# A change to a kernel

A Trainium2 kernel in raw Bass. Each change is traced through the code before it is run; then its result is given, and at the end why.

## The inputs

From the reference program:

~~~python
kernel_name = 'mk_gps_d2_gnn_r8_e9a270'
~~~

The reference program's inputs, by name, type and shape:

~~~text
x: float32 [1250, 512]
src: int32 [21250]
dst: int32 [21250]
L0_gnn_Wl1: float32 [512, 512]
L0_gnn_bl1: float32 [512]
L0_gnn_Wr1: float32 [512, 512]
L0_gnn_Wl2: float32 [512, 512]
L0_gnn_bl2: float32 [512]
L0_gnn_Wr2: float32 [512, 512]
L0_mix_Wq: float32 [512, 512]
L0_mix_Wk: float32 [512, 512]
L0_mix_Wv: float32 [512, 512]
L0_mix_W1: float32 [512, 512]
L0_mix_W2: float32 [512, 512]
L0_ffn_Wg: float32 [512, 8]
L0_ffn_bg: float32 [8]
L0_ffn_W1: float32 [8, 512, 256]
L0_ffn_b1: float32 [8, 256]
L0_ffn_W2: float32 [8, 256, 512]
L0_ffn_b2: float32 [8, 512]
L1_gnn_W1: float32 [512, 1024]
L1_gnn_b1: float32 [1024]
L1_gnn_W2: float32 [1024, 512]
L1_gnn_b2: float32 [512]
L1_mix_W_qk: float32 [1024, 512]
L1_ffn_ln_g: float32 [512]
L1_ffn_ln_b: float32 [512]
L1_ffn_Wq: float32 [512, 512]
L1_ffn_Wk: float32 [512, 512]
L1_ffn_Wv: float32 [512, 512]
L1_ffn_Wo: float32 [512, 512]
L1_ffn_qn_g: float32 [64]
L1_ffn_kn_g: float32 [64]
L1_ffn_gate_W: float32 [512, 8]
L1_ffn_gate_b: float32 [8]
L1_ffn_W1: float32 [8, 512, 256]
L1_ffn_b1: float32 [8, 256]
L1_ffn_W2: float32 [8, 256, 512]
L1_ffn_b2: float32 [8, 512]
~~~

## The kernel

This version passes the check below. Parts that the changes do not touch are left out, as marked.

~~~python
from contextlib import ExitStack
import concourse.bass as bass
from concourse import mybir
F32 = mybir.dt.float32
F32R = mybir.dt.float32r
BF16 = mybir.dt.bfloat16
F16 = mybir.dt.float16
I32 = mybir.dt.int32
ALU = mybir.AluOpType
ACT = mybir.ActivationFunctionType
AX_X = mybir.AxisListType.X
N = 1250
D = 512
TILE = 125
NT = N // TILE
FB = D // 128
CH = [(0, 500), (500, 500), (1000, 250)]
E = 8
HID = 256
HEADS, DH = 8, 64
# ... lines 21 to 24 left out
LASTWIN = N - WIN
# ... lines 26 to 29 left out
def build(nc, x, src, dst, L0_gnn_Wl1, L0_gnn_bl1, L0_gnn_Wr1, L0_gnn_Wl2, L0_gnn_bl2, L0_gnn_Wr2,
# ... lines 31 to 37 left out
    with ctx:
        def at(name, shape, dt, offset):
            return nc.alloc_sbuf_tensor_at(name, shape, dt, offset=offset)
# ... lines 41 to 59 left out
        SLOT = 20480
        S = [A0 + 50016 + SLOT * k for k in range(6)]
        WA0 = S[5] + SLOT
        WB0 = WA0 + 16384
        M0 = WB0 + 16384
        CNTB = at("CNTB", [128, N], F32, M0)
        ident = at("ident", [128, 128], F32, M0 + 5024)
        identb = at("identb", [128, 128], BF16, M0 + 5536)
        causal = at("causal", [125, 125], BF16, M0 + 5792)
        m = M0 + 6048
        LNS = [at(f"LNS{r}", [125, 16], F32, m + 64 * r) for r in range(2)]
# ... lines 71 to 79 left out
        xnT = Pair("xnT", [128, FB, N], S[2], SLOT)
# ... lines 81 to 93 left out
        WA = Pair("WA", [128, FB, D], WA0)
        WB = Pair("WB", [128, FB, D], WB0)
        ctxp = Pair("ctx", [128, FB, D], A0)
        kT = [at(f"kT{r}", [128, N], F32, A0 + 16384 + 5024 * r) for r in range(2)]
# ... lines 98 to 103 left out
        AT = at("AT", [125, NT, N], F32R, A0)
        AT32 = at("AT32", [125, NT, N], F32, A0)
# ... lines 106 to 108 left out
        grpI = at("grpI", [GROUPS, N], I32, e0 + 2048)
        srcR = at("srcR", [85, 2, 125], F32, e0 + 7072)
        dstR = at("dstR", [85, 2, 125], F32, e0 + 8096)
        grpR = at("grpR", [GROUPS, N], F32, e0 + 9120)
# ... lines 113 to 120 left out
        iota = at("iota", [125, N], F16, e1)
        iotaw = at("iotaw", [125, WIN], F16, e1 + 2528)
        onesR = at("onesR", [125, 128], F32R, e0 + 2048)
        ohs = [at(f"ohs{r}", [125, N], BF16, e1 + 7808 + 2528 * r) for r in range(NOH)]
# ... lines 125 to 131 left out
        hT = Pair("hT", [128, FB, N], S[4], SLOT)
        inv0 = at("inv0", [128, N], F32, S[4])
        INVB = at("INVB", [128, N], F32, WB0)
        sc = [at(f"sc{r}", [128, 500], F32, WB0 + 5024 + 2016 * r) for r in range(2)]
        xw = [at(f"xw{r}", [125, D], F32, WA0 + 2048 * r) for r in range(WIDE)]
        xnw = [at(f"xnw{r}", [125, D], F32, WA0 + 8192 + 2048 * r) for r in range(2)]
        BIAS = 32
        acc = at("acc", [125, NT, D], F32, S[0])
        hE = [Pair(f"hE{r}", [128, 2, N], S[4 + r], 10016) for r in range(2)]
        W1P = [Pair(f"mW1{r}", [128, FB, HID], (WA0, WB0)[r]) for r in range(2)]
        W2P = [Pair(f"mW2{r}", [128, 2, D], (WA0, WB0)[r] + 8192) for r in range(2)]
# ... lines 143 to 153 left out
        gT = [Pair(f"gT{s}", [E, N], (S[5], A0)[s], 5024) for s in range(2)]
# ... lines 155 to 161 left out
        xq = [at(f"xq{r}", [125, D], F32, S[5] + 16384 + 2048 * r) for r in range(2)]
        q2 = [Pair(f"q2_{r}", [128, FB, QC], S[1] + 8064 * r, 4032) for r in range(2)]
        zT = Pair("zT", [128, FB, N], S[2], SLOT)
        h1T = Pair("h1T", [128, FB, N], S[1], lo_at=S[5])
        y3 = Pair("y3", [125, NT, D], S[4], lo_at=S[0])
        xg = [at(f"xg{r}", [125, D], F32, (S[1], S[1] + 2048, S[1] + 16384, S[1] + 18432)[r]) for r in range(WIDE)]
        xnA = [at(f"xnA{r}", [125, D], F32, S[1] + 4096 + 2048 * r) for r in range(2)]
        xnB = [at(f"xnB{r}", [125, D], F32, S[1] + 8192 + 2048 * r) for r in range(2)]
        b2B = at("b2B", [125, D], F32, S[1] + 12288)
        gt_ = at("gt", [125, D], F32, S[1] + 14336)
        hxT = Pair("hxT", [128, FB, N], S[2], SLOT)
        QA = at("QA", [128, HEADS, N], F32R, A0)
        QA32 = AsF32(QA)
        KA = at("KA", [128, HEADS, N], F32R, S[0])
        KA32 = AsF32(KA)
        KLO = at("KLO", [128, FB, N], F32R, S[4])
        V32 = at("V32", [125, NT, D], F32, S[5])
        V = Pair("V", [125, NT, D], S[2], SLOT)
        sqr = [at(f"sqr{r}", [125, D], F32, A0 + 40000 + 2048 * r) for r in range(2)]
# ... lines 181 to 190 stand in the diff
        negm = at("negm", [125, NT, 2], F32, XA + 9344)
        ones64 = at("ones64", [125, DH], F32, XA + 9440)
        maskall = at("maskall", [125, 125], BF16, XA + 9696)
        OT32 = at("OT32", [128, FB, N], F32, S[5])
        OT = at("OT", [128, FB, 2, N], F32R, A0)
        yT = Pair("yT", [128, FB, N], S[2], SLOT)
        def dram(name, shape):
            return nc.dram_tensor(name, shape, F32, kind="Internal").ap()
        torch_w = {"Wl1": L0_gnn_Wl1, "Wr1": L0_gnn_Wr1, "Wl2": L0_gnn_Wl2, "Wr2": L0_gnn_Wr2,
                   "Wqk0": L1_mix_W_qk[0:D, :], "Wqk1": L1_mix_W_qk[D:2 * D, :]}
        WT = {k: dram("WT_" + k, (D, D)) for k in torch_w}
        xa = dram("x_mixed", (N, D))
        xb = dram("x_r2", (N, D))
        xc = dram("x_one", (N, D))
        xd = dram("x_two", (N, D))
        xe = dram("x_mix1", (N, D))
        xf = dram("x_three", (N, D))
        def sem(name):
            return ctx.enter_context(nc.semaphore(name))
        filled = [sem(f"filled{b}") for b in range(BANKS)]
        drained = [sem(f"drained{b}") for b in range(BANKS)]
        hi_done = sem("hi_done")
        dve_step, act_step, pool_step = sem("dve_step"), sem("act_step"), sem("pool_step")
# ... lines 214 to 238 left out
        moe_in = [sem("moe0_in"), sem("moe1_in")]
        iota_ready = sem("iota_ready")
        wg_hi, wg_ready = sem("wg_hi"), sem("wg_ready")
        lg_less, lg_exp, gate_ready = sem("lg_less"), sem("lg_exp"), sem("gate_ready")
        hid_done, hid_hi, hid_ready = sem("hid_done"), sem("hid_hi"), sem("hid_ready")
        w_in = [[sem(f"w{m + 1}_in{r}") for m in range(2)] for r in range(2)]
        w_hi = [sem(f"w{m + 1}_hi") for m in range(2)]
        w_ready = [sem(f"w{m + 1}_ready") for m in range(2)]
        bias_placed = sem("bias_placed")
        x2_sum, xn2_lo = sem("x2_sum"), sem("xn2_lo")
        k_min, k_exped, k_hi, k_ready, k_used = (sem(n) for n in ("k_min", "k_exped", "k_hi", "k_ready", "k_used"))
        q_min, q_exped, q_hi, q_ready = (sem(n) for n in ("q_min", "q_exped", "q_hi", "q_ready"))
        kacc_done, self_loops = sem("kacc_done"), sem("self_loops")
        xs_whole, xs_scaled, xs_hi, xs_ready = (sem(n) for n in ("xs_whole", "xs_scaled", "xs_hi", "xs_ready"))
        z_hi, z_ready = sem("z_hi"), sem("z_ready")
        h1_hi, h1_ready = sem("h1_hi"), sem("h1_ready")
        y3_hi, y3_ready = sem("y3_hi"), sem("y3_ready")
        b2_in, x3_sum = sem("b2_in"), sem("x3_sum")
        hx_hi, hx_ready = sem("hx_hi"), sem("hx_ready")
        v_hi, v_ready = sem("v_hi"), sem("v_ready")
# ... lines 259 to 264 stand in the diff
        place, uses = {}, [0] * BANKS
        def plan(key, bank_):
            uses[bank_] += 1
            assert key not in place
            place[key] = (bank_, uses[bank_])
        ring_at = [0]
        def plan_ring(keys, ring=tuple(range(BANKS))):
            for key in keys:
                plan(key, ring[ring_at[0] % len(ring)])
                ring_at[0] += 1
        WORK = [("wt", w, ib) for w in ("k", "2") for ib in range(FB)] + [("vec",)]
        WORK += [("mi", b) for b in range(FB)] + [("g", b) for b in range(FB)]
        WORK += [("wt", "q", ib) for ib in range(FB)]
        def work_after(i):
            return WORK[2 * i:2 * i + 2] if i < NT - 1 else WORK[2 * i:]
        for i in range(NT):
            plan_ring([("xt", 0, i)] + work_after(i))
        for b in range(FB + 1):
            if b == 0:
                plan_ring([("k", 0, c) for c in range(3)])
# ... lines 285 to 355 left out
        NQ = N // QC
# ... lines 357 to 369 left out
                plan_ring([("xt", 4, i - 2)])
            if i >= 3:
                plan_ring([("pv", i - 3)])
        HX = [(f, c) for f in range(FB) for c in range(3)]
        PIECES = [(a, i, q) for i in range(NT) for a in range(2) for q in range(i // 4 + 1)]
        def piece_width(i, q):
            return min(4, i + 1 - 4 * q) * TILE
        def pieces_of(i):
            return [("mx", 0, *p) for p in PIECES if p[1] == i]
        def max_work(b):
            return [("mx", b, *p) for p in PIECES] + [("mt", b, c) for c in range(3)]
        for w in ("q", "k"):
            for i in range(NT + 1):
                if i < NT:
                    plan_ring([("p" + w, i)])
                if i >= 1:
                    plan_ring([("t" + w, i - 1)])
                if w == "k" and i >= 3:
                    plan_ring(pieces_of(i - 3))
        plan_ring(pieces_of(NT - 2) + pieces_of(NT - 1) + [("mt", 0, c) for c in range(3)])
# ... lines 390 to 395 stand in the diff
        def valid(c, j):
            o, w = CH[c]
            return (2 * TILE if TILE * j - o >= 2 * TILE else 0), w
        def chunk_after(g):
            if g >= LAG:
                b, c, a, j = STEPS[g - LAG]
                if a == 1 and j == last_key(c):
                    return (b, c)
            return None
        ring_at[0] = 0
        ov_no = [0]
        between = []
        for g in range(len(STEPS) + LAG):
            if g < len(STEPS):
                plan(("sT", g), g % 3)
                if g % PER_PAIR == 0 and STEPS[g][0] + 1 < FB:
                    between = max_work(STEPS[g][0] + 1)
            if g >= LAG:
                b, c, a, j = STEPS[g - LAG]
                if j == 0:
# ... lines 416 to 425 left out
        def bank(key):
            return PS[:, place[key][0], :]
        def completed(eng, key, later=0):
            b, n = place[key]
            eng.wait_ge(filled[b], later + n)
        def carried(eng, key, later=0):
            b, n = place[key]
            eng.wait_ge(drained[b], later + n)
        def drain(ins, key):
            ins.then_inc(drained[place[key][0]], 1)
        def natural(w):
            return w.rearrange("(b p) n -> p b n", p=128)
        def row(v, parts=TILE):
            return v.rearrange("(a n) -> a n", a=1).broadcast_to((parts, v.shape[0]))
# ... lines 440 to 464 left out
        act_his, dve_los = [], []
        block = ctx.enter_context(nc.Block())
        @block.sync
        def _(sp):
# ... lines 469 to 474 left out
            def load_vectors():
# ... lines 476 to 481 left out
                for name, v in (("qn_g", L1_ffn_qn_g), ("kn_g", L1_ffn_kn_g)):
                    for h in range(2):
                        sp.dma_start(vecs[COL[name]:COL[name] + 1, h * DH:(h + 1) * DH],
# ... lines 485 to 513 left out
            for i in range(NT + 1):
# ... lines 515 to 523 left out
                if i >= 1:
                    carried(sp, ("mo", i - 1))
                    sp.dma_start(xav[i - 1], xt_[(i - 1) % 2][:]).then_inc(x_out[(i - 1) % 2], 16)
                    for _, name, ib in torch_after(i - 1):
                        if ib == FB - 1:
                            store_transpose(names.index(name))
# ... lines 530 to 541 left out
            def load_transposed(name):
                n = names.index(name)
# ... lines 544 to 631 left out
            completed(sp, ("sT", 2 * PER_PAIR - 1))
# ... lines 633 to 646 left out
        def _(pool):
            steps = [0]
            def link(ins):
                steps[0] += 1
                ins.then_inc(pool_step, 1)
                pool.wait_ge(pool_step, steps[0])
            link(pool.memset(ident[:], 0.0))
            pool.affine_select(out=ident[:], in_=ident[:], compare_op=ALU.not_equal, fill=1.0, base=0,
# ... lines 655 to 661 left out
            link(pool.tensor_copy(identb[:], ident[:]))
            def rounded(pair):
                was = pair.lo32[:]
                none = zero[0:was.shape[0], 0:1].broadcast_to((was.shape[0], was.shape[1] * was.shape[2]))\
# ... lines 666 to 677 left out
            link(pool.iota(iota[:], pattern=[[1, N]], base=0, channel_multiplier=0,
# ... lines 679 to 693 left out
            def split_gate_weights(s):
                pool.wait_ge(moe_in[s], 48)
                for n, pair in enumerate((WgP[s], b2P[s])):
# ... lines 697 to 727 left out
                    x_plus_acc(0, i + 2)
                pool.wait_ge(ln_hi, NT + i + 1)
                pool.tensor_tensor(xn2.lo[:, i, :], xnm[i % 2][:], xn2.hi32[:, i, :], ALU.subtract)\
                    .then_inc(xn2_lo, 1)
            split("Wqk1")
            pool.wait_ge(xn2_lo, NT)
            completed(pool, ("xt", 2, NT - 1))
            for i in range(NT - WIDE, NT):
                x_stored(pool, ("xm0", i))
            pool.memset(kacc[:], 0.0).then_inc(kacc_done, 1)
            for i in range(NT):
                if i == 1:
                    split("Wqk0")
                carried(pool, ("k2", i))
                pool.wait_ge(kacc_done, i + 1)
                pool.tensor_tensor(kacc[:], kacc[:], kx[i % 3][:], ALU.add).then_inc(kacc_done, 1)
            completed(pool, ("kv", FB - 1))
            for i in range(NT):
                pool.tensor_tensor(xn2.lo32[:, i, :], xn2.hi32[:, i, :], xn2.lo[:, i, :].bitcast(F32), ALU.add)\
                    .then_inc(xs_whole, 1)
# ... lines 748 to 753 stand in the diff
                pool.wait_ge(v_hi, i + 1)
                pool.tensor_tensor(V.lo[:, i, :], V32[:, i, :], V.hi32[:, i, :], ALU.subtract).then_inc(v_ready, 1)
            wo_work = [(part, kb) for kb in range(FB) for part in ("hi", "lo")]
            def split_wo(n):
                part, kb = wo_work[n]
                if part == "hi":
                    pool.wait_ge(wo_in, 16)
                    pool.tensor_tensor(Wo.hi[:, kb, :], Wo.lo32[:, kb, :], zero[:, 0:1].broadcast_to((128, D)),
                                       ALU.add).then_inc(wo_hi, 1)
                else:
                    pool.wait_ge(wo_hi, kb + 1)
                    pool.tensor_tensor(Wo.lo[:, kb, :], Wo.lo32[:, kb, :], Wo.hi32[:, kb, :], ALU.subtract)\
                        .then_inc(wo_ready, 1)
            for g, (b, c, a, j) in enumerate(STEPS):
                carried(pool, ("sT", g))
                off, w = valid(c, j)
                if j == 0:
                    if (b, c) != (0, 0):
                        completed(pool, ("ss", *((b, c - 1) if c else (b - 1, 2))))
                    pool.tensor_tensor(sacc[a][:, 0:w], P[g % NP][:, 0:w], zero[0:TILE, 0:1].broadcast_to((TILE, w)),
                                       ALU.add).then_inc(p_added, 1)
                else:
                    pool.wait_ge(p_added, g)
                    pool.tensor_tensor(sacc[a][:, off:w], sacc[a][:, off:w], P[g % NP][:, off:w], ALU.add)\
# ... lines 778 to 785 left out
        def _(act):
            def hi(key, dst_, src_):
                completed(act, key)
                act_his.append(key)
                act.activation(dst_, src_, ACT.Copy).then_inc(hi_done, 1)
            def ln_sqrt(s, i):
                n = lnno[(s, i)]
                st = LNS[n % 2]
                act.wait_ge(ln_var, n + 1)
                act.activation(st[:, 9:10], st[:, 8:9], ACT.Sqrt).then_inc(ln_std, 1)
# ... lines 796 to 799 left out
            def work_hi(key):
# ... lines 801 to 803 left out
                elif key[0] == "mi":
                    b = key[1]
                    act.wait_ge(mi_sum, b + 1)
                    act.activation(MI.hi[:, b, :], MI.lo32[:, b, :], ACT.Copy).then_inc(mi_hi, 1)
# ... lines 808 to 810 left out
            for i in range(NT + 1):
                if i + 1 < NT:
                    ln_sqrt(0, i + 1)
                if i < NT:
                    act.wait_ge(ln_xnf, i + 1)
                    act.activation(xn.hi[:, i, :], xnf[i % 2][:], ACT.Copy).then_inc(ln_hi, 1)
# ... lines 817 to 820 left out
            def k_exp(b):
# ... lines 822 to 825 left out
                for c, (o, w) in enumerate(CH):
# ... lines 827 to 830 left out
            for b in range(FB + 1):
                if b + 1 < FB:
                    k_exp(b + 1)
                if b < FB:
# ... lines 835 to 842 left out
                    drain(act.activation(c1f[:], bank(("c1", b)), ACT.Copy), ("c1", b))
                    hi(("c1t", b), c1[b % 2].hi[:], bank(("c1t", b)).rearrange("p (c d) -> p c d", c=FB))
                if b > 0:
                    carried(act, ("cx", b - 1))
                    act.activation(ctxp.hi[:, b - 1, :], cxt[:], ACT.Copy).then_inc(cx_hi, 1)
# ... lines 848 to 855 left out
            for i in range(NT):
                if i + 1 < NT:
                    q_exp(i + 1)
                for key in torch_after(i):
                    _, name, ib = key
                    n = names.index(name)
# ... lines 862 to 864 left out
                    drain(act.activation(wout[n % 2][:, ib, :], bank(key), ACT.Copy), key)
# ... lines 866 to 904 left out
            for f in range(FB):
                for c, (o, w) in enumerate(CH):
# ... lines 907 to 911 left out
            for f in range(FB):
                for c, (o, w) in enumerate(CH):
# ... lines 914 to 926 left out
            def acc_starts(s):
                for c, (o, w) in enumerate(CH):
                    hi(("gt", s, c), gT[s].hi[:, o:o + w], bank(("gt", s, c))[0:E, 0:w])
                for i in range(NT):
                    key = ("ac", s, i)
                    completed(act, key)
                    drain(act.activation(acc[:, i, :], bank(key)[0:TILE, :], ACT.Copy), key)
            def hidden(s, e, e_, later, func):
                act.wait_ge(bias_placed, e_ + (E * s + 1))
                for f in range(2):
                    if f == 1 and e == 0:
                        gate_exp(s)
                    for c, (o, w) in enumerate(CH):
# ... lines 940 to 953 left out
            for i in range(NT + 1):
                if i + 1 < NT:
                    ln_sqrt(2, i + 1)
                if i < NT:
                    act.wait_ge(ln_xnf, lnno[(2, i)] + 1)
                    act.activation(xn2.hi[:, i, :], xnm[i % 2][:], ACT.Copy).then_inc(ln_hi, 1)
                if i >= 1:
                    ln_T_hi(2, i - 1, xnT)
            for i in range(NT):
# ... lines 963 to 967 left out
                act.activation(kp[i % 2].hi[:], kx[i % 3][:], ACT.Copy).then_inc(k_hi, 1)
# ... lines 969 to 975 left out
            def q_his(g, f):
                carried(act, ("q2", g, f))
                act.activation(q2[g % 2].hi[:, f, :], q2[g % 2].lo32[:, f, :], ACT.Copy).then_inc(q_hi, 1)
            for g in range(NQ):
# ... lines 980 to 984 left out
                for i in (2 * g, 2 * g + 1):
                    act.wait_ge(xs_scaled, i + 1)
                    act.activation(xn2.hi[:, i, :], xn2.lo32[:, i, :], ACT.Copy).then_inc(xs_hi, 1)
            for n, (f, c) in enumerate(HX):
                o, w = CH[c]
                carried(act, ("z", f, c))
                act.activation(zT.hi[:, f, o:o + w], zT.lo32[:, f, o:o + w], ACT.Copy).then_inc(z_hi, 1)
            x_stored(act, ("xq", NT - 2))
            x_stored(act, ("xq", NT - 1))
            for hf in range(2):
                for f, c in HX:
                    o, w = CH[c]
# ... lines 997 to 1002 left out
                    act.activation(h1T.hi[:, f, o:o + w], h1T.lo32[:, f, o:o + w], ACT.Copy).then_inc(h1_hi, 1)
                for i in range(NT):
                    key = ("yy", hf, i)
                    if hf == 0:
                        completed(act, key)
                        drain(act.activation(y3.lo32[:, i, :], bank(key)[0:TILE, :], ACT.Copy,
                                             scale=dinc[:, i:i + 1]), key)
                    else:
                        carried(act, key)
                        act.activation(y3.hi[:, i, :], y3.lo32[:, i, :], ACT.Copy).then_inc(y3_hi, 1)
            def gained(i):
                key = ("xt", 4, i)
                completed(act, key)
                sl = slice(i * TILE, (i + 1) * TILE)
# ... lines 1017 to 1022 left out
                act.activation(hxT.hi[:, :, sl], hxT.lo32[:, :, sl], ACT.Copy).then_inc(hx_hi, 1)
            def v_out(i):
                completed(act, ("pv", i))
                drain(act.activation(V32[:, i, :], bank(("pv", i))[0:TILE, :], ACT.Copy), ("pv", i))
# ... lines 1027 to 1047 left out
            even, odd = slice(0, HEADS, 2), slice(1, HEADS, 2)
            up, down = slice(0, DH), slice(DH, 2 * DH)
            def transposed(w, i):
                return bank(("t" + w, i))[:, 0:FB * TILE].rearrange("p (b n) -> p b n", b=FB)
            for s, (w, dst_, gain) in enumerate((("q", QA, "qn_g"), ("k", KA, "kn_g"))):
                g_ = ccol[:, COL[gain]:COL[gain] + 1]
                squares(s, w, 0)
                roots(s, 0)
                for i in range(NT):
                    if i + 1 < NT:
                        squares(s, w, i + 1)
                        roots(s, i + 1)
                    key = ("t" + w, i)
                    sl = slice(i * TILE, (i + 1) * TILE)
                    completed(act, key)
                    t_ = transposed(w, i)
                    act.activation(dst_[up, even, sl], t_[up], ACT.Copy, scale=g_[up])
                    act_his.append(key)
                    act.activation(dst_[down, odd, sl], t_[down], ACT.Copy, scale=g_[down]).then_inc(hi_done, 1)
                    if w == "k":
                        act.wait_ge(hi_done, len(act_his))
                        act.activation(KA[down, even, sl], KA32[up, even, sl], ACT.Copy)
                        act.activation(KA[up, odd, sl], KA32[down, odd, sl], ACT.Copy).then_inc(k_twice, 1)
            def used_by_v(eng, g):
                b, c, a, j = STEPS[g]
                if j == last_key(c):
# ... lines 1074 to 1089 stand in the diff
                drain(act.activation(P[g % NP][:, off:w], bank(key)[0:TILE, off:w], ACT.Exp), key)
                carried(act, key)
                if g >= NPT:
                    used_by_v(act, g - NPT)
                act.activation(PT[g % NPT].hi[:, off:w], P[g % NP][:, off:w], ACT.Copy).then_inc(p_hi, 1)
                if (b, c) != (0, 0) and (a, j) == (1, 1):
                    out_hi(3 * b + c - 1)
            out_hi(len(CHUNKS) - 1)
            for f, c in WO:
                o, w = CH[c]
                hi(("wo", f, c), yT.hi[:, f, o:o + w], bank(("wo", f, c))[:, 0:w])
            hiddens(1, ACT.Gelu_apprx_tanh)
        @block.vector
        def _(dve):
            steps = [0]
            def link(ins):
                steps[0] += 1
                ins.then_inc(dve_step, 1)
                dve.wait_ge(dve_step, steps[0])
            def lo(key, dst_, src_, hi_):
                dve_los.append(key)
                dve.wait_ge(hi_done, len(dve_los))
                drain(dve.tensor_tensor(dst_, src_, hi_, ALU.subtract), key)
            def ln_stats(s, i, x_):
                n = lnno[(s, i)]
                st = LNS[n % 2]
                if n >= 2:
                    dve.wait_ge(ln_xnf, n - 1)
                link(dve.bn_stats(st[:, 0:6], x_))
                link(dve.bn_aggr(st[:, 6:8], st[:, 0:6]))
                dve.tensor_scalar(st[:, 8:9], st[:, 7:8], EPS, None, ALU.add).then_inc(ln_var, 1)
            def ln_norm(s, i, x_, xnf_):
                n = lnno[(s, i)]
                st = LNS[n % 2]
                dve.wait_ge(ln_std, n + 1)
                link(dve.reciprocal(st[:, 10:11], st[:, 9:10]))
                dve.tensor_scalar(xnf_, x_, st[:, 6:7], st[:, 10:11], ALU.subtract, ALU.mult).then_inc(ln_xnf, 1)
            def ln_T_lo(s, i, T):
                key = ("xt", s, i)
                sl = slice(i * TILE, (i + 1) * TILE)
                lo(key, T.lo[:, :, sl], bank(key)[:, 0:FB * TILE].rearrange("p (b n) -> p b n", b=FB), T.hi32[:, :, sl])
            def work_lo(key):
# ... lines 1132 to 1138 left out
                elif key[0] == "mi":
# ... lines 1140 to 1143 left out
                    sl = slice(b * 128, (b + 1) * 128)
                    dve.tensor_tensor(MI.lo32[:, b, sl], MI.lo32[:, b, sl], ident[:], ALU.add).then_inc(mi_sum, 1)
# ... lines 1146 to 1168 left out
            def k_maxs(b):
                o_ = 8 * (b % 2)
                for c, (o, w) in enumerate(CH):
# ... lines 1172 to 1214 left out
            def edge_rows():
# ... lines 1216 to 1221 left out
                for a in range(2):
                    dve.tensor_scalar(gD[:, a * GROUPS:(a + 1) * GROUPS], ident[0:GROUPS, 0:GROUPS], gst[:, a:a + 1],
                                      None, ALU.mult).then_inc(idx_f, 1)
            def edge_windows():
# ... lines 1226 to 1248 left out
                dve.tensor_tensor(rel[:].rearrange("p (g t) -> p g t", g=GROUPS),
                                  wB[:, 0:GROUPS].rearrange("p (g a) -> p g a", a=1).broadcast_to((TILE, GROUPS, GT)),
# ... lines 1251 to 1288 left out
            def add_group(g, half, w):
# ... lines 1290 to 1292 left out
                ps = PS[0:TILE, 3 * half:3 * half + 3, :].rearrange("p b (j w) -> p (b j) w", w=WIN)[:, 0:NT, :]
# ... lines 1294 to 1307 left out
            with dve.Else():
# ... lines 1309 to 1324 left out
                dve.tensor_copy(AT32[:, :, LASTWIN:N],
                                PS[0:TILE, 0:3, :].rearrange("p b (j w) -> p (b j) w", w=WIN)[:, 0:NT, :])\
                    .then_inc(all_taken, 1)
            for c, (o, w) in enumerate(CH):
# ... lines 1329 to 1348 left out
            for f in range(FB):
                for c, (o, w) in enumerate(CH):
# ... lines 1351 to 1385 left out
            def over(a):
                return a.rearrange("p (t a) -> p t a", a=1).broadcast_to((TILE, NT, E))
            def logits_less_max(s):
                bias_to_place(s, 0, 0)
                bias_to_place(s, 1, 1)
                for c, (o, w) in enumerate(CH):
# ... lines 1392 to 1397 left out
                bg_ = bgB[s][:].rearrange("p (a e) -> p a e", a=1).broadcast_to((TILE, NT, E))
# ... lines 1399 to 1407 left out
            def gate_transposed(s):
                for c, (o, w) in enumerate(CH):
# ... lines 1410 to 1415 left out
            def hidden_parts(s, e, e_, later):
                h = hE[e % 2]
                for n, (f, c) in enumerate([(f, c) for f in range(2) for c in range(3)]):
                    o, w = CH[c]
# ... lines 1420 to 1449 left out
            io_ = iota8[:].rearrange("p (a e) -> p a e", a=1).broadcast_to((TILE, NT, E))
# ... lines 1451 to 1477 left out
            with dve.If(fit == 1):
                for j in range(NT):
                    sl = slice(j * TILE, (j + 1) * TILE)
                    ins = dve.tensor_tensor(AT[:, j, sl], AT[:, j, sl].bitcast(F32), ident[0:TILE, 0:TILE], ALU.add)
                ins.then_inc(self_loops, 1)
            with dve.Else():
                for j in range(NT):
                    sl = slice(j * TILE, (j + 1) * TILE)
                    ins = dve.tensor_tensor(AT32[:, j, sl], AT32[:, j, sl], ident[0:TILE, 0:TILE], ALU.add)
# ... lines 1487 to 1552 left out
            for n, (f, c) in enumerate(HX):
                o, w = CH[c]
# ... lines 1555 to 1560 left out
            for hf in range(2):
                for n, (f, c) in enumerate(HX):
                    o, w = CH[c]
# ... lines 1564 to 1577 left out
            def hx_lo(i):
                sl = slice(i * TILE, (i + 1) * TILE)
# ... lines 1580 to 1607 left out
            def unit_sums(s, i):
# ... lines 1609 to 1614 left out
                dve.tensor_scalar(cols[0:TILE, c:c + 8], cols[0:TILE, c:c + 8], 1e-12, (1.0, 1.0 / DH)[s], ALU.add,
                                  ALU.mult).then_inc(unit_sum, 1)
            def unit_norm(s, w, i):
# ... lines 1618 to 1624 left out
                    completed(dve, ("tq", NT - 2 + i))
                drain(dve.tensor_tensor(unit[i % 2][:].rearrange("p (h d) -> p h d", h=HEADS),
                                        bank(("p" + w, i))[0:TILE, :].rearrange("p (h d) -> p h d", h=HEADS),
                                        r.rearrange("p (h a) -> p h a", a=1).broadcast_to((TILE, HEADS, DH)),
                                        ALU.mult), ("p" + w, i))
            def max_part(key):
                b = key[1]
                if key[0] == "mx":
                    _, b, a, i, q = key
                    completed(dve, key)
                    ins = dve.tensor_reduce(chmax[:, a, i, q:q + 1], bank(key)[0:TILE, 0:piece_width(i, q)], AX_X,
                                            ALU.max)
                    drain(ins, key)
                    if key == ("mx", b, *PIECES[-1]):
                        carried(dve, key)
                        if b > 0:
                            completed(dve, ("mt", b - 1, 2))
                        dve.tensor_reduce(negm[:].rearrange("p t a -> p a t"), chmax[:], AX_X, ALU.max,
                                          negate=True).then_inc(max_found, 1)
                else:
# ... lines 1645 to 1653 stand in the diff
            dve.memset(chmax[:], -3e38).then_inc(att_ready, 1)
            for s, (w, gain) in enumerate((("q", "qn_g"), ("k", "kn_g"))):
                g_ = ccol[:, COL[gain]:COL[gain] + 1]
                unit_sums(s, 0)
                unit_norm(s, w, 0)
                for i in range(NT):
                    if i + 1 < NT:
                        unit_sums(s, i + 1)
                        unit_norm(s, w, i + 1)
                    key = ("t" + w, i)
                    sl = slice(i * TILE, (i + 1) * TILE)
                    t_ = bank(key)[:, 0:FB * TILE].rearrange("p (b n) -> p b n", b=FB)
                    dve_los.append(key)
                    dve.wait_ge(hi_done, len(dve_los))
                    if w == "q":
                        outs = (QA[down, even, sl], QA[up, odd, sl])
                        ins = (QA32[up, even, sl], QA32[down, odd, sl])
                    else:
                        outs = (KLO[up, :, sl], KLO[down, :, sl])
                        ins = (KA32[up, even, sl], KA32[down, odd, sl])
                    for a in range(2):
                        half = (up, down)[a]
                        last = dve.scalar_tensor_tensor(out=outs[a], in0=t_[half], scalar=g_[half], in1=ins[a],
                                                        op0=ALU.mult, op1=ALU.subtract)
                    drain(last, key)
                    if w == "k" and i >= 2:
                        dve.wait_ge(att_ready, 1)
                        for key in pieces_of(i - 2):
                            max_part(key)
            def out_lo(n):
                b, c = n // 3, n % 3
                o, w = CH[c]
                dve.wait_ge(ot_hi, n + 1)
                dve.tensor_tensor(OT[:, b, 1, o:o + w], OT32[:, b, o:o + w], OT[:, b, 0, o:o + w].bitcast(F32),
                                  ALU.subtract).then_inc(ot_ready, 1)
            def chunk_out(b, c):
                o, w = CH[c]
                completed(dve, ("ss", b, c))
                if (b, c) == (0, 0):
                    dve.wait_ge(v_ready, NT)
                drain(dve.reciprocal(OT32[:, b, o:o + w], bank(("ss", b, c))[:, 0:w]), ("ss", b, c))
                carried(dve, ("ss", b, c))
                for a, half in enumerate((up, down)):
                    key = ("ov", b, c, a)
                    completed(dve, key)
                    drain(dve.tensor_tensor(OT32[half, b, o:o + w], OT32[half, b, o:o + w], bank(key)[half, 0:w],
                                            ALU.mult), key)
                carried(dve, ("ov", b, c, 0))
                carried(dve, ("ov", b, c, 1))
                dve.memset(cols[:, 36:37], 0.0).then_inc(ot_whole, 1)
# ... lines 1704 to 1715 stand in the diff
            for g, (b, c, a, j) in enumerate(STEPS):
                off, w = valid(c, j)
                if g % PER_PAIR == 0 and b + 1 < FB:
                    between = max_work(b + 1)
                if asked:
                    max_part(asked.pop())
                if between and not chunk_after(g - 1):
                    asked.append(between.pop(0))
                dve.wait_ge(p_hi, g + 1)
                dve.tensor_tensor(PT[g % NPT].lo[:, off:w], P[g % NP][:, off:w], PT[g % NPT].hi32[:, off:w],
                                  ALU.subtract).then_inc(p_ready, 1)
                if (b, c) != (0, 0) and (a, j) == (1, 2):
                    out_lo(3 * b + c - 1)
                if chunk_after(g):
                    chunk_out(*chunk_after(g))
            chunk_out(FB - 1, 2)
            out_lo(3 * FB - 1)
            for f, c in WO:
                o, w = CH[c]
                lo(("wo", f, c), yT.lo[:, f, o:o + w], bank(("wo", f, c))[:, 0:w], yT.hi32[:, f, o:o + w])
# ... lines 1736 to 1742 left out
        def _(pe):
# ... lines 1744 to 1756 left out
            al = slice(None)
            def blk(b, w=128):
                return slice(b * w, (b + 1) * w)
            def product(key, out_, pairs):
                for n, (l, r) in enumerate(pairs):
                    ins = mm3(out_, l, r, n == 0, n == len(pairs) - 1)
                done(ins, key)
            def ln_T(s, i, xnf_):
                pe.wait_ge(ln_xnf, lnno[(s, i)] + 1)
                o = opened(("xt", s, i))
                for b in range(FB):
                    ins = pe.transpose(o[:, blk(b, TILE)], xnf_[:, blk(b)], ident[0:TILE, 0:TILE])
# ... lines 1769 to 1772 left out
            def w_block_T(w, raw_, ib):
                o = opened(("wt", w, ib))
                for ob in range(FB):
                    ins = pe.transpose(o[:, blk(ob)], raw_[:, ob, blk(ib)], ident[:])
                done(ins, ("wt", w, ib))
            def work(key):
# ... lines 1779 to 1784 left out
                elif key[0] == "vec":
                    pe.wait_ge(vecs_in, 16 * 10)
                    done(pe.transpose(opened(key)[:, 0:54], vecs[:], ident[0:54, 0:54]), key)
# ... lines 1788 to 1809 left out
            def k_block(b):
                for c, (o, w) in enumerate(CH):
                    product(("k", b, c), opened(("k", b, c))[:, 0:w],
                            [(of(WA, al, kb, blk(b)), of(xnT, al, kb, slice(o, o + w))) for kb in range(FB)])
            k_block(0)
            for b in range(FB + 1):
                if b + 1 < FB:
                    k_block(b + 1)
                if b < FB:
                    for c in range(3):
                        carried(pe, ("k", b, c))
                    for q in range(3):
                        o = opened(("kt", b, q))
                        for t in range(min(4, NT - 4 * q)):
                            ins = pe.transpose(o[0:TILE, blk(t)], kT[b % 2][:, blk(4 * q + t, TILE)], ident[:])
# ... lines 1825 to 1832 left out
                    for cb in range(FB):
                        ins = pe.transpose(o[:, blk(cb)], c1f[:, blk(cb)], ident[:])
# ... lines 1835 to 1839 left out
            def edge_columns():
# ... lines 1841 to 1843 left out
                for a, rows in enumerate((srcR, dstR)):
                    for h in range(2):
                        ins = pe.transpose(o[0:TILE, 170 * a + 85 * h:170 * a + 85 * h + 85], rows[:, h, :], ident[0:85, 0:85])
# ... lines 1847 to 1854 left out
            for i in range(NT):
                if i + 1 < NT:
                    q_tile(i + 1)
                for _, name, ib in torch_after(i):
                    n = names.index(name)
# ... lines 1860 to 1864 left out
                for b in range(FB):
                    ins = pe.transpose(o[:, blk(b, TILE)], qe[i % 2][:, blk(b)], ident[0:TILE, 0:TILE])
# ... lines 1867 to 1880 left out
            def tile_counts(half, os, od, first, last):
                for j in range(NT):
                    o_ = PS[0:TILE, 3 * half + j // 4, blk(j % 4)]
# ... lines 1884 to 1886 left out
            def in_degrees(counts, ones):
                for c, (o_, w_) in enumerate(CH):
# ... lines 1889 to 1892 left out
            def group_counts(g, half):
                pe.wait_ge(window_free, g + 1)
                pe.wait_ge(dst_ready, g + 1)
                for t in range(GT):
                    pe.wait_ge(src_ready, g * GT + (t + 1))
                    tile_counts(half, ohs[(half * GT + t) % NOH], ohd[half][:, t, :], t == 0, t == GT - 1)\
# ... lines 1899 to 1923 left out
            for i in range(NT):
                ins = pe.transpose(o[0:TILE, i:i + 1], CNTB[0:1, blk(i, TILE)], ident[0:1, 0:1])
# ... lines 1926 to 1931 left out
            for f in range(FB):
                for c, (o, w) in enumerate(CH):
                    product(("r1", f, c), opened(("r1", f, c))[:, 0:w],
                            [(of(WB, al, kb, blk(f)), of(xnT, al, kb, slice(o, o + w))) for kb in range(FB)])
            def counts_moving(key, p, f, c, fast_):
                o, w = CH[c]
# ... lines 1938 to 1990 left out
            def gate_logits(s, T):
                pe.wait_ge(wg_ready, 2 * s + 1)
                for c, (o, w) in enumerate(CH):
                    key = ("lt", s, c)
                    product(key, opened(key)[0:E, 0:w],
                            [(of(WgP[s], al, kb, al), of(T, al, kb, slice(o, o + w))) for kb in range(FB)])
# ... lines 1997 to 2000 left out
                for i in range(NT):
                    ins = pe.transpose(o[0:TILE, E * i:E * i + E], gT[s].lo32[:, blk(i, TILE)], ident[0:E, 0:E])
                done(ins, ("lg", s))
                hidden_products(s, 0, 0, 0, T, (1,))
            def gates_and_biases(s):
                pe.wait_ge(gate_ready, s + 1)
                for q, (o_, w_) in enumerate(CH):
                    o = opened(("gt", s, q))
                    for t in range(w_ // TILE):
                        ins = pe.transpose(o[0:E, blk(t, TILE)], gate[:, o_ // TILE + t, :], ident[0:TILE, 0:TILE])
# ... lines 2011 to 2017 left out
            def hidden_products(s, e, e_, later, T, halves=(0, 1)):
                pe.wait_ge(w_ready[0], e_ + (E * s + 1))
                w1 = W1P[1 - e % 2]
                for f in halves:
                    for c, (o, w) in enumerate(CH):
                        key = ("hd", s, e, f, c)
                        product(key, opened(key, later)[:, 0:w],
                                [(of(w1, al, kb, blk(f)), of(T, al, kb, slice(o, o + w))) for kb in range(FB)])
# ... lines 2026 to 2103 left out
            for hf in range(2):
                unit_split(pe, "gW1" + "ab"[hf])
                for f, c in HX:
                    o, w = CH[c]
                    product(("h1", hf, f, c), opened(("h1", hf, f, c))[:, 0:w],
                            [(of(WB, al, kb, blk(f)), of(zT, al, kb, slice(o, o + w))) for kb in range(FB)])
# ... lines 2110 to 2128 left out
            def scores_for_max(key):
                if key[0] == "mx":
# ... lines 2131 to 2136 left out
                    ins = pe.matmul(o[:, 0:even_w], QA[:, h, blk(i, TILE)], KA[:, h, 500 * q:500 * q + even_w],
# ... lines 2138 to 2141 left out
                else:
                    _, b, c = key
                    o_, w_ = CH[c]
                    pe.wait_ge(max_found, b + 1)
                    o = opened(key)
                    for t in range(w_ // TILE):
                        ins = pe.transpose(o[0:2, blk(t, TILE)], negm[:, o_ // TILE + t, :], ident[0:TILE, 0:TILE])
                    done(ins, key)
            pe.wait_ge(hx_ready, NT)
            for w, unit_, W in (("q", "aWq", WA), ("k", "aWk", WB)):
                unit_split(pe, unit_)
                for i in range(NT + 1):
                    if i < NT:
                        product(("p" + w, i), opened(("p" + w, i))[0:TILE, :],
                                [(of(hxT, al, kb, blk(i, TILE)), of(W, al, kb, al)) for kb in range(FB)])
                    if i >= 1:
                        key = ("t" + w, i - 1)
                        carried(pe, ("p" + w, i - 1))
                        o = opened(key)
                        for b in range(FB):
                            ins = pe.transpose(o[:, blk(b, TILE)], unit[(i - 1) % 2][:, blk(b)], ident[0:TILE, 0:TILE])
                        done(ins, key)
                    if w == "k" and i >= 3:
                        carried(pe, ("tq", NT - 1))
                        pe.wait_ge(k_twice, i - 1)
                        for key in pieces_of(i - 3):
# ... lines 2168 to 2184 stand in the diff
                    ins = pe.matmul(o[:, d:d + TILE], causal[:], identb[0:TILE, 0:TILE], start=False, stop=True)
                done(ins, key)
            def product_with_v(g):
                b, c, a, j = STEPS[g]
                off, w = valid(c, j)
                key = ("ov", b, c, a)
                pe.wait_ge(p_ready, g + 1)
                pe.wait_ge(v_ready, j + 1)
                o = opened(key) if j == 0 else bank(key)
                ins = mm3(o[:, off:w], of(V, al, j, blk(b)), of(PT[g % NPT], al, slice(off, w)), j == 0,
                          j == last_key(c))
                if j < last_key(c):
                    ins.then_inc(pt_used, 1)
                    return
                done(ins, key)
                if a == 0:
                    return
                pe.wait_ge(p_added, g + 1)
                o = opened(("ss", b, c))
                for a_ in range(2):
                    ins = pe.matmul(o[DH * a_:DH * a_ + DH, 0:w], ones64[:], sacc[a_][:, 0:w], start=True, stop=True)
                done(ins, ("ss", b, c))
            pe.wait_ge(k_twice, NT)
            carried(pe, ("tk", NT - 1))
# ... lines 2209 to 2214 stand in the diff
                    for c_ in range(3):
                        carried(pe, ("mt", b, c_))
                    if b + 1 < FB:
                        between = max_work(b + 1)
                scores(g)
                if g >= LAG:
                    product_with_v(g - LAG)
                if between and not chunk_after(g - 1):
                    scores_for_max(between.pop(0))
            for g in range(len(STEPS) - LAG, len(STEPS)):
                product_with_v(g)
            pe.wait_ge(wo_ready, FB)
            for f, c in WO:
                o, w = CH[c]
                if f == 0:
                    pe.wait_ge(ot_ready, 3 * FB - 2 + c)
                product(("wo", f, c), opened(("wo", f, c))[:, 0:w],
                        [(of(Wo, al, kb, blk(f)), (OT[:, kb, 0, o:o + w], OT[:, kb, 1, o:o + w])) for kb in range(FB)])
            for f, c in HX:
                carried(pe, ("wo", f, c))
# ... lines 2235 to 2239 left out
        assert act_his == dve_los
# ... lines 2241 to 2245 left out
def kernel(**inputs):
# ... lines 2247 to 2256 left out
    args.append(nc.dram_tensor("out_0_dram", (N, D), _mybir.dt.float32, kind="ExternalOutput").ap())
# ... lines 2258 to 2260 left out
~~~

## The check

Each version is built for the chip and then run in the instruction-level simulator with its race detector on. The run must end, and the outputs must be finite and agree with the reference within bounds. A version can fail by a data race, a semaphore race, a deadlock, NaN or inf, wrong values, a read of memory that it has not written, or a refusal by the build. The simulator fills memory that was never written with NaN and refuses most reads of bytes that still belong to an earlier tile. The race detector takes semaphore waits and drains, with what follows from them, as order. Queue order serves between TensorE's matmuls and transposes, except in the row-tile case below; on another engine it does not order a compute instruction's write after an earlier compute instruction's read, whatever the distance. It also counts as data races, when nothing orders them, two engines on one PSUM bank and 32-partition quadrant, reads included; two matmuls from different row tiles of one tiling mode into one bank and quadrant; and two Pool instructions in which different Q7 cores both read or both write the same 16 partitions, the cores being counted from each operand's start partition. A wait on an engine's compute instruction covers its earlier compute instructions. Most reads of SBUF or PSUM bytes last written under another tensor's name are refused, padding included.

## Change 1, to the kernel above

~~~diff
--- before.py
+++ after.py
@@ -181,10 +181,11 @@
         unit = [at(f"unit{r}", [125, D], F32, A0 + 44096 + 2048 * r) for r in range(2)]
         XA, XB = A0 + 40000, WB0
         sel = at("sel", [128, 2, 128], F32R, XA)
-        rowmax = at("rowmax", [128, N], F32R, M0)
+        rowmax = [at(f"rowmax{r}", [128, N], F32R, (M0, WA0 + 10048)[r]) for r in range(2)]
         sacc = [at(f"sacc{a}", [125, 500], F32, XA + 1024 + 2016 * a) for a in range(2)]
-        NP, NPT = 8, 4
+        NP, NPT = 3, 4
         P = [at(f"P{r}", [125, 500], F32, WA0 + 2016 * r) for r in range(NP)]
+        QZ = [at(f"QZ{r}", [128, 2, 500], F32R, (XA + 5056, WA0 + 6048)[r]) for r in range(2)]
         Wo = Pair("Wo", [128, FB, D], S[0])
         PT = [Pair(f"PT{r}", [125, 500], XB + 4032 * r, 2016) for r in range(NPT)]
         chmax = at("chmax", [125, 2, NT, 3], F32, XA + 9088)
@@ -259,6 +260,7 @@
         squared, unit_sum, unit_root, unit_done = (sem(n) for n in ("squared", "unit_sum", "unit_root", "unit_done"))
         k_twice = sem("k_twice")
         att_ready, max_found = sem("att_ready"), sem("max_found")
+        qz_zero, qz_ready = sem("qz_zero"), sem("qz_ready")
         p_hi, p_ready, p_added, pt_used = sem("p_hi"), sem("p_ready"), sem("p_added"), sem("pt_used")
         wo_in, wo_hi, wo_ready = sem("wo_in"), sem("wo_hi"), sem("wo_ready")
         ot_whole, ot_hi, ot_ready = sem("ot_whole"), sem("ot_hi"), sem("ot_ready")
@@ -390,6 +392,8 @@
         STEPS = [(b, c, a, j) for b in range(FB) for c in range(3) for a in range(2)
                  for j in range((CH[c][0] + CH[c][1]) // TILE)]
         PER_PAIR = len(STEPS) // FB
+        CHUNKS = [(b, c) for b in range(FB) for c in range(3)]
+        OPENS = [g for g, st in enumerate(STEPS) if st[2] == 0 and st[3] == 0]
         LAG = 3
         def last_key(c):
             return (CH[c][0] + CH[c][1]) // TILE - 1
@@ -748,6 +752,12 @@
             for name in ("gW1a", "gW2a", "gW1b", "gW2b", "aWv", "aWq", "aWk"):
                 split(name)
             completed(pool, ("pk", NT - 1))
+            for r in range(2):
+                link(pool.memset(QZ[r][DH:128, 0, :].bitcast(F32), 0.0))
+                link(pool.memset(QZ[r][0:DH, 1, :].bitcast(F32), 0.0))
+            link(pool.memset(rowmax[0][:].bitcast(F32), 0.0))
+            pool.memset(rowmax[1][:].bitcast(F32), 0.0).then_inc(qz_zero, 1)
+            pool.wait_ge(qz_zero, 1)
             none = zero[0:TILE, 0:1].broadcast_to((TILE, D))
             for i in range(NT):
                 pool.tensor_tensor(V.hi[:, i, :], V32[:, i, :], none, ALU.add).then_inc(v_hi, 1)
@@ -1074,16 +1084,28 @@
                     completed(eng, ("ov", b, c, a))
                 else:
                     eng.wait_ge(pt_used, sum(st[3] < last_key(st[1]) for st in STEPS[:g + 1]))
-            CHUNKS = [(b, c) for b in range(FB) for c in range(3)]
             def out_hi(n):
                 b, c = CHUNKS[n]
                 o, w = CH[c]
                 act.wait_ge(ot_whole, n + 1)
                 act.activation(OT[:, b, 0, o:o + w], OT32[:, b, o:o + w], ACT.Copy).then_inc(ot_hi, 1)
+            def q_alone(n):
+                b, c = CHUNKS[n]
+                o, w = CH[c]
+                if n >= 2:
+                    completed(act, ("sT", OPENS[n - 1] - 1))
+                for a, half in enumerate((up, down)):
+                    ins = act.activation(QZ[n % 2][half, a, 0:w], QA32[half, 2 * b + a, o:o + w], ACT.Copy)
+                ins.then_inc(qz_ready, 1)
+            completed(act, ("pk", NT - 1))
+            act.wait_ge(hi_done, len(act_his))
+            q_alone(0)
             for g, (b, c, a, j) in enumerate(STEPS):
                 key = ("sT", g)
                 off, w = valid(c, j)
                 completed(act, key)
+                if g in OPENS and OPENS.index(g) + 1 < len(OPENS):
+                    q_alone(OPENS.index(g) + 1)
                 if g >= NP:
                     act.wait_ge(p_ready, g - NP + 1)
                     act.wait_ge(p_added, g - NP + 1)
@@ -1645,9 +1667,8 @@
                     _, b, c = key
                     o, w = CH[c]
                     completed(dve, key)
-                    rows_ = slice(32 * b, 32 * b + 2)
                     dve.wait_ge(max_found, b + 1)
-                    drain(dve.tensor_copy(rowmax[rows_, o:o + w], bank(key)[0:2, 0:w]), key)
+                    drain(dve.tensor_copy(rowmax[b % 2][0:2, o:o + w], bank(key)[0:2, 0:w]), key)
             even, odd = slice(0, HEADS, 2), slice(1, HEADS, 2)
             up, down = slice(0, DH), slice(DH, 2 * DH)
             completed(dve, ("a3", NT - 1))
@@ -1704,12 +1725,8 @@
             completed(dve, ("tk", NT - 1))
             dve.memset(ones64[:], 1.0)
             dve.memset(maskall[:], -1e30)
-            for b in range(FB):
-                rows_ = slice(32 * b, 32 * b + 2)
-                ins = dve.tensor_copy(sel[rows_, :, :],
-                                      ident[rows_, 32 * b:32 * b + 2].rearrange("p (a n) -> p a n", n=1)
-                                      .broadcast_to((2, 2, 128)))
-            ins.then_inc(att_ready, 1)
+            dve.tensor_copy(sel[:], ident[:, 0:2].rearrange("p (a n) -> p a n", n=1).broadcast_to((128, 2, 128)))                .then_inc(att_ready, 1)
+            dve.wait_ge(qz_zero, 1)
             for key in pieces_of(NT - 2) + pieces_of(NT - 1) + [("mt", 0, c) for c in range(3)]:
                 max_part(key)
             between, asked = [], []
@@ -2168,17 +2185,18 @@
                             scores_for_max(key)
             def scores(g):
                 b, c, a, j = STEPS[g]
-                h, hi_rows = 2 * b + a, slice(DH * a, DH * a + DH)
+                h = 2 * b + a
                 q0 = CH[c][0]
                 off, w = valid(c, j)
                 key = ("sT", g)
                 o = opened(key)[0:TILE]
                 qs = slice(q0 + off, q0 + w)
                 pe.matmul(o[:, off:w], KA[:, h, blk(j, TILE)], QA[:, h, qs], start=True, stop=False)
-                pe.matmul(o[:, off:w], KLO[hi_rows, b, blk(j, TILE)], QA[hi_rows, h, qs], start=False, stop=False)
+                n = CHUNKS.index((b, c))
+                pe.wait_ge(qz_ready, n + 1)
+                pe.matmul(o[:, off:w], KLO[:, b, blk(j, TILE)], QZ[n % 2][:, a, off:w], start=False, stop=False)
                 d = TILE * j - q0
-                rows_ = slice(32 * b, 32 * b + 2)
-                ins = pe.matmul(o[:, off:w], sel[rows_, a, 0:TILE], rowmax[rows_, qs], start=False, stop=d < 0)
+                ins = pe.matmul(o[:, off:w], sel[:, a, 0:TILE], rowmax[b % 2][:, qs], start=False, stop=d < 0)
                 if d >= 0:
                     if d > off:
                         pe.matmul(o[:, off:d], maskall[:], identb[0:TILE, 0:TILE], start=False, stop=False)
@@ -2209,6 +2227,7 @@
             for key in pieces_of(NT - 2) + pieces_of(NT - 1) + [("mt", 0, c) for c in range(3)]:
                 scores_for_max(key)
             pe.wait_ge(att_ready, 2)
+            pe.wait_ge(qz_zero, 1)
             between = []
             for g, (b, c, a, j) in enumerate(STEPS):
                 if g % PER_PAIR == 0:
~~~

### Trace

Step 1. Hunks, in order.
- Tensors: `rowmax` becomes two buffers (M0 and WA0+10048); `NP` goes from 8 to 3; `QZ` is new at XA+5056 and WA0+6048.
- Semaphores: `qz_zero` and `qz_ready` are new.
- Plan: `CHUNKS` moves up and `OPENS` is new.
- Pool: four linked memsets of QZ halves, one linked memset of `rowmax[0]`, and one of `rowmax[1]` that increments `qz_zero`, all behind `completed(pool, ("pk", NT - 1))`.
- ACT: `q_alone(n)` copies one 64-row half of QA per head into QZ and increments `qz_ready`. It is called before the loop and at each chunk opening but the last.
- DVE: `max_part` writes `rowmax[b % 2][0:2, ...]`; `sel` is one full copy; there is a wait on `qz_zero`.
- PE: the low product and the rowmax product now contract over 128 rows; waits on `qz_ready` and `qz_zero` are added.

Step 2. Space in the WA region, 16384 bytes. P takes 3*2016 = 6048. QZ[1] covers 6048 to 10048 (2*500*4 = 4000). rowmax[1] covers 10048 to 15048. Nothing overlaps inside the stage. WA weights serve the "pq" products, which precede every "pk" product on PE, so pk 9 complete covers them.

Step 3. Space in the XA region, XA = A0+40000. `sel` is 0 to 1024, and sacc is 1024 to 5056 with its padding. QZ[0] is 5056 to 9056. chmax is 9088 to 9328, negm 9344 to 9424, ones64 9440 to 9696, and maskall 9696 to 9946. The end is A0+49946, below S[0] = A0+50016. Among tensors of the attention loop, the placement is disjoint.

Step 4. Which earlier tensors share QZ[0]'s bytes? In absolute terms QZ[0] is A0+45056 to A0+49056. The line `unit = [at(f"unit{r}", [125, D], F32, A0 + 44096 + 2048 * r) ...]` gives unit[0] = A0+44096 to 46144 and unit[1] = A0+46144 to 48192. So QZ[0] overlaps unit[0] over 45056 to 46144 and all of unit[1]. The question is whether unit is finished when Pool first writes QZ[0].

Step 5. Pool's first write. Its guard is `completed(pool, ("pk", NT - 1))`, which waits on `filled` for the product of tile 9 of the k projection. Then comes `link(pool.memset(QZ[r][DH:128, 0, :].bitcast(F32), 0.0))` with r = 0: partitions 64 to 127, bytes 45056 to 47056. The next memset covers partitions 0 to 63, bytes 47056 to 49056. The `link` waits are on `pool_step` alone, so they bring in no order from PE or DVE.

Step 6. The last uses of unit, run by hand for w = "k".
- PE at i = 9 issues product ("pk", 9), then `carried(pe, ("pk", 8))`, then transposes `unit[(i - 1) % 2]` = unit[0] for ("tk", 8). These come after pk 9 in PE order.
- PE at i = 10 does `carried(pe, ("pk", 9))` and transposes unit[1] for ("tk", 9).
- DVE at loop i = 8 runs `unit_norm(s, w, 9)`, whose `drain(dve.tensor_tensor(unit[i % 2][:]..., bank(("p" + w, i)) ...), ("p" + w, i))` writes unit[1] from the bank of pk 9. That is necessarily after pk 9 completes, and after the tile's unit sums as well.

Both the DVE write of unit[1] and the transposes of units 0 and 1 lie after the very event Pool waits for.

Step 7. Could another wait order them? For Pool to come later it would need a wait on drained pk 9, or on filled tk 8 and tk 9. The lines between its pk wait and the memsets are all in the hunk, and hold none. For Pool to come earlier, DVE's `unit_norm` and PE's transposes would have to come after a signal that follows Pool's memsets, such as `qz_zero`. DVE's only wait on `qz_zero` comes after `completed(dve, ("tk", NT - 1))`, and PE's comes before the STEPS loop, after `carried(pe, ("tk", NT - 1))`. Some lines of `unit_norm` (1618 to 1624) are left out, but nothing before this change could wait on a semaphore created by it. They cannot supply the order through `qz_zero` either, since the diff does not touch them. No order exists between Pool's memset of partitions 64 to 124, bytes 46144 to 47056, and DVE's write of unit[1]. The same is true against the ("tk", 8) transposes over 45056 to 46144.

Step 8. Consequence in time. The DVE write may land after the zeros, leaving unit data in the rows of QZ[0] that must be zero. Alternatively Pool's zeros may hit unit before its transpose. The detector reports the unordered pair when the second access is made, ahead of any later read by the score matmuls.

Step 9. `q_alone(0)`: ACT waits for pk 9 and then for `hi_done` at `len(act_his)`, which includes the copies of ("tk", 9). Those follow the last transposes, so ACT's own writes to QZ[0] are clear of unit. They cover [0:64, 0] and [64:128, 1], disjoint from the memset halves. Both QZ halves are awaited by PE through `qz_zero` and `qz_ready`.

Step 10. QZ reuse. `q_alone(n)` runs at g = OPENS[n-1] and writes QZ[n % 2], last read in chunk n-2, whose last step is OPENS[n-1]-1. The wait names exactly that step. With CH ends at 500, 1000 and 1250, the key counts are 4, 8 and 10, so OPENS begins 0, 8, 24, 44. For n = 2, the call at g = 8 waits sT 7, which PE has issued. PE waits `qz_ready` 3 only at g = 24, so no cycle appears.

Step 11. NP = 3 with LAG = 3. Exp of g waits `p_ready` and `p_added` at g-2. At a chunk boundary with last step e, Pool's step e+1 waits for "ss", which PE issues after scores(e+3). That score needs bank e%3 drained by exp e, and the exp of e+3 comes later. DVE reaches `chunk_out` at g = e+3 after `p_hi` e+4. This needs exp e+3, hence `p_added` e+1, which follows "ss". The chain moves forward.

Step 12. Operands. `sel[:, a, :]` is one only in row a, and `rowmax` is zeroed on all rows before DVE fills rows 0 and 1, with `dve.wait_ge(qz_zero, 1)` first. rowmax[b % 2] for pair b+1 was last read in pair b-1, ahead on PE of the "mt" transposes. KLO has all 128 rows written as up and down, and the QZ zeros cancel the other head. The arithmetic is sound.

Step 13. Weighing. The buffer accounting inside the attention loop holds, and neither the semaphores nor the math shows a fault. The fault that stands is the early memset of QZ[0] over unit, unordered on every schedule with DVE's normalisation of tile 9 and with the last k transposes. Wrong values or a refused read of foreign bytes could follow, but the unordered accesses come first. The forecast is a data race.

Verdict before the run: it fails with a data race (chance of passing: 4 in 100).

### Result

The version failed with a data race.

~~~text
RaceCondition: Single-core race (core 0)
WRITE(QZ0_290) without proper synchronization with prior op READ(unit0_280) which is PE instruction #7154, but this WRITE is only synchronized with PE instructions through #7152.
Prior Instruction I-16681 :  PE Matmult out=[dt.float32@PS_set+2173:[[4096, 128], [1, 125]]] in=[dt.float32@ident_50_set:[[128, 125], [1, 125]], dt.float32@unit0_280_set+128:[[512, 125], [1, 128]]] start_tensor_calc=True stop_tensor_calc=True is_transpose=True tile_size=(128, 128) tile_position=(0, 0) 
Current Instruction I-1083 :  PL Memset wait:S[filled3]>=71 out=[dt.float32@QZ0_290_set+64000:[[1000, 64], [1, 500]]] mode=Const constant=0  update:S[pool_step]++1
~~~

## Trying a fix

Steps 4 to 7 found it. The memset with filled3>=71 writes QZ0; PE #7154 reads unit0+128, elements 128 to 255, overlapping from element 240. Only PE through #7152 is ordered. Pool must wait for ("tk", NT - 1), which follows every use of both units.

~~~diff
--- before.py
+++ after.py
@@ -752,5 +752,5 @@
             for name in ("gW1a", "gW2a", "gW1b", "gW2b", "aWv", "aWq", "aWk"):
                 split(name)
-            completed(pool, ("pk", NT - 1))
+            completed(pool, ("tk", NT - 1))
             for r in range(2):
                 link(pool.memset(QZ[r][DH:128, 0, :].bitcast(F32), 0.0))
~~~

The last transpose group follows pk 9 and, through its drained wait, DVE's write of unit[1]; PE completion covers the earlier tk 8 reads. The wait therefore keeps the old order for V.hi and adds the missing one. DVE and PE wait on qz_zero only after tk 9, and V is needed later, so no cycle appears. The remaining risk is a fault in the three-buffer P loop or an unprinted user of the WA region. Chance of passing: 86 in 100.

The patched version passed the check.

The run confirms that the wait on ("tk", NT - 1) orders Pool's memsets after the uses of `unit`, and no second fault showed; the patched version was not run on a chip. It cures the fault and keeps the whole change. It gives up some overlap: the memsets of `QZ[1]` and `rowmax`, and the `V.hi` and `V.lo` splits, now also wait for the last transposes, though none of these lies over `unit`.

## Why change 1 failed

The rule follows from the check's text: when two engines access the same bytes and at least one of them writes, semaphore waits or drains, or what follows from them, must order the later access after the earlier one. Before the change the wait on ("pk", NT - 1) stood directly before the writes to `V.hi` and `V.lo`, at S[2] and S[3], away from `unit`. The Trainium skill's architecture page calls unsynced concurrent access a real hazard, so a chip could transpose zeros in place of `unit` data, or keep `unit` data where zeros must stand.

The trace in hindsight. The forecast was right, by the right cause. Steps 4 to 7 decided it. The DVE write of `unit[1]` in Step 6 was not reported, but follows from the printed lines.

Step 7 is false in "a wait on drained pk 9, or on filled tk 8 and tk 9": drained pk 9 covers only the DVE write, not the PE transposes; filled tk 9 is what suffices. Step 12 is false in "rowmax[b % 2] for pair b+1": pair b+1 uses `rowmax[(b + 1) % 2]`, the buffer last read in pair b-1, so its conclusion holds. Step 11 is false in "hence `p_added` e+1, which follows "ss"": the count e+1 is reached by Pool's step e, and PE waits for it with `pe.wait_ge(p_added, g + 1)` before it issues "ss". The count that follows "ss" is e+2, which exp e+4 waits for, so the chain still moves forward.

The patched version keeps NP = 3, the QZ reuse and the two rowmax buffers, so its pass bears out the conclusions of Steps 10 to 12 for the check.

To carry over. When a new buffer is placed over an earlier stage's scratch, and its first writer reuses a wait already in the code, list the last readers and writers of those bytes and check that this wait, or another one before the write, orders the write after each of them. Here the last transposes follow them all, and the projection product does not.
